# A change to a kernel

A Trainium2 kernel in raw Bass. Each change is traced through the code before it is run; then its result is given, and at the end why.

## The inputs

From the reference program:

~~~python
kernel_name = 'mk_flamingo_gated_d2_seqx_r8_8bfa4c'
~~~

The reference program's inputs, by name, type and shape:

~~~text
x: float32 [4, 256, 256]
ctx_512: float32 [4, 256, 64]
g_xattn: float32 [2]
g_ffn: float32 [2]
L0_xattn_W_k: float32 [64, 64]
L0_xattn_b_k: float32 [64]
L0_xattn_ln_gamma: float32 [256]
L0_xattn_ln_beta: float32 [256]
L0_ffn_gate_w: float32 [1024, 256]
L0_ffn_gate_b: float32 [1024]
L0_ffn_val_w: float32 [1024, 256]
L0_ffn_val_b: float32 [1024]
L0_ffn_out_w: float32 [256, 1024]
L0_ffn_out_b: float32 [256]
L1_xattn_Wq: float32 [2048, 256]
L1_xattn_w_kc_q: float32 [16, 128, 192]
L1_xattn_w_kc_kv: float32 [16, 128, 64]
L1_xattn_W_qr: float32 [16, 192, 64]
L1_xattn_W_kr: float32 [16, 64, 64]
L1_xattn_Wo: float32 [256, 2048]
L1_ffn_gating_w: float32 [256, 8]
L1_ffn_w1: float32 [8, 256, 1024]
L1_ffn_b1: float32 [8, 1024]
L1_ffn_w2: float32 [8, 1024, 256]
L1_ffn_b2: float32 [8, 256]
~~~

## The kernel

This version passes the check below. Parts that the changes do not touch are left out, as marked.

~~~python
from contextlib import ExitStack
import numpy as np
import concourse.bass as bass
from concourse import mybir
ALU = mybir.AluOpType
ACT = mybir.ActivationFunctionType
AX = mybir.AxisListType
F32 = mybir.dt.float32
F16 = mybir.dt.float16
BF16 = mybir.dt.bfloat16
U32 = mybir.dt.uint32
P = 128
B, S, D = 4, 256, 256
T = B * S
NT = T // P
TPB = S // P
KC = D // P
DC = 64
FH = 4 * D
NH, HK, DCQ = 16, 128, 192
HALF = DCQ // 2
G = 4
NG = NH // G
QT = G * HALF // P
NGB = B * NG
NHB = B * NH
NE, TOPK, EH = 8, 2, 1024
MH = EH // P
CAP = -(-T * TOPK * 5 // (NE * 4))
SLOTS = NE * CAP
W3 = CAP - 2 * P
RW = 2 * D + 2 * (1 + NE)
WS = 64.0
MAGIC = 12582912.0
PASSES = ((0, 0), (0, 1), (1, 0))
TURN = (0, 2, 1, 3)
def program(nc, A, out):
    ctx = ExitStack()
    with ctx:
        def sb(name, shape, dt=F32):
            return ctx.enter_context(nc.sbuf_tensor(name, shape, dt))
        def sem(name):
            return ctx.enter_context(nc.semaphore(name))
        def carve(arena, kb):
            at = [0]
            def take(shape, dt=F32):
                n = int(np.prod(shape)) * (4 if dt in (F32, U32) else 2) // 4
                a = arena[:, at[0]:at[0] + n]
                at[0] += n
                assert at[0] <= kb * 256, (at[0], kb)
                if dt != F32:
                    a = a.bitcast(dt)
                if len(shape) == 2:
                    a = a.rearrange("p (a b) -> p a b", a=shape[0])
                if len(shape) == 3:
                    a = a.rearrange("p (a b c) -> p a b c", a=shape[0], b=shape[1])
                return a
            return take
        psum = ctx.enter_context(nc.psum_tensor("psum", [P, 8 * 512], F32))
# ... lines 60 to 63 left out
        identf = sb("identf", [P, P])
        ident16 = sb("ident16", [P, P], F16)
        identb = sb("identb", [P, P], BF16)
        onesf = sb("onesf", [P, P])
# ... lines 68 to 80 left out
        yt_f = lp([KC, T])
        yth = yt_f[:, 0, :].bitcast(F16).rearrange("p (a b) -> p a b", a=KC)
        ytl = yt_f[:, 1, :].bitcast(F16).rearrange("p (a b) -> p a b", a=KC)
        m1 = [lp([KC, 2, NH * HALF], F16) for _ in range(2)]
        zq = lp([NH * D])
        zp = zq[:, 0:NG * 2 * 2 * P].rearrange("p (a b) -> p a b", a=NG * 2)
        nn = [lp([NH // 2, D], F16) for _ in range(2)]
        tabs = lp([2 * QT * 2 * S])
        cosq, sinq = [tabs[:, i * 2 * QT * S:(i + 1) * 2 * QT * S].rearrange("p (a b) -> p a b", a=QT) for i in range(2)]
        kvt = [lp([T], F16) for _ in range(2)]
        kvr = [lp([NT, DC], F16) for _ in range(2)]
        lw = sb("lw", [P, 34 * 256])
        se = sb("se", [P, 69 * 256])
# ... lines 94 to 125 left out
        rope = w2([QT, 512])
        qz = [w2([2, 512], F16) for _ in range(2)]
        e_sb = w2([2, 512])
        at = [w2([2, 512], F16) for _ in range(2)]
        cxn = w2([512])
        ct = [w2([512], F16) for _ in range(2)]
        kvdup = raw.rearrange("p a b -> p (a b)").rearrange("p (t j d) -> p t j d", t=NT, j=2)
        nmax = sb("nmax", [P, 2, TPB])
        esum = sb("esum", [P, 2, TPB, G])
        rsum = sb("rsum", [P, 2, TPB, G])
        kcos = sb("kcos", [P, TPB, DC])
        ksin = sb("ksin", [P, TPB, DC])
        s1 = carve(se, 69)
        r1 = s1([28 * 256])
        r2 = s1([20 * 256])
        gb_b = s1([FH])
        vb_b = s1([FH])
        ob_b = s1([D])
        gtern = s1([KC, FH], BF16)
        vtern = s1([KC, FH], BF16)
        otern = s1([FH // P, D], BF16)
        wraw = [r1[:, 2048 * i:2048 * (i + 1)] for i in range(3)]
        wq = zq.rearrange("p (a b) -> p a b", a=NH)
        kcq = tabs.rearrange("p (a b) -> p a b", a=NH)
        zl = r1[:, 0:4096].rearrange("p (a b) -> p a b", a=NG * 2 * 4)
        zr = r1[:, 4096:4096 + NG * 3 * P].rearrange("p (a b) -> p a b", a=NG)
        woT = r2[:, 0:4096].rearrange("p (a b) -> p a b", a=NH)
        kckv = r2[:, 4096:5120].rearrange("p (a b) -> p a b", a=NH)
        wabs = sb("wabs", [P, 3])
        gw = sb("gw", [P, 3])
        thr = sb("thr", [P, 3])
        nthr = sb("nthr", [P, 3])
        am = sb("am", [P, NT])
        qs = sb("qs", [P, NT])
        sgs = sb("sgs", [P, NT])
        svs = sb("svs", [P, NT])
        am2 = sb("am2", [P, NT])
        qs2 = sb("qs2", [P, NT])
        sos = sb("sos", [P, NT])
        s3 = carve(se, 69)
        eraw = s3([2, KC * EH])
        we = [[s3([2, KC * EH], F16) for _ in range(2)] for _ in range(2)]
        b2b = s3([NE, D])
        rows_w = s3([NT * RW // 2])
        rows = rows_w.bitcast(F16).rearrange("p (t c) -> p t c", t=NT)
        rows_u = rows_w.bitcast(U32).rearrange("p (t c) -> p t c", t=NT)
        rows_tok = rows_u[:, :, D]
        rows_wt = rows_w.rearrange("p (t c) -> p t c", t=NT)[:, :, D + 1:D + 1 + NE]
        yt4 = s3([KC, S])
        w3 = carve(lw, 34)
        slots_w = w3([3 * RW // 2])
        slots = slots_w.bitcast(F16).rearrange("p (i c) -> p i c", i=3)
        slots_u = slots_w.bitcast(U32).rearrange("p (i c) -> p i c", i=3)
        slots_tok = slots_u[:, :, D]
        slots_wt = slots_w.rearrange("p (i c) -> p i c", i=3)[:, :, D + 1:D + 1 + NE]
        bufT = w3([2, KC * CAP], F16)
        hs = [w3([MH, CAP], F16) for _ in range(2)]
        hr = w3([2, CAP])
        oe = w3([6, D])
        b2c = zq[:, NG * 2 * 2 * P:NG * 2 * 2 * P + NE * P].rearrange("p (e c) -> p e c", e=NE)
        b1s = sb("b1s", [P, NE * MH])
        b1w = sb("b1w", [P, NE * MH])
        gwt = sb("gwt", [P, KC, NE])
        trib = sb("trib", [P, P], BF16)
        onesb = sb("onesb", [P, P], BF16)
        iota8 = sb("iota8", [P, NE])
        spare = sb("spare", [P, 1])
        mx = sb("mx", [P, NT])
        el = sb("el", [P, NT, NE])
        es = sb("es", [P, NT])
        gates = sb("gates", [P, NT, NE])
        v8 = sb("v8", [P, NT, 8])
        i8 = sb("i8", [P, NT, 8], U32)
        idf = sb("idf", [P, NT, TOPK])
        oh = sb("oh", [P, NT, TOPK, NE])
        ohs = sb("ohs", [P, NT, NE], BF16)
        pr = sb("pr", [P, NT, TOPK, NE])
        pos = sb("pos", [P, NT, TOPK])
        val = sb("val", [P, NT, TOPK])
        base = sb("base", [P, NT, TOPK])
        sl = sb("sl", [P, NT, TOPK])
        sl2 = sb("sl2", [P, NT, TOPK])
        scat = sb("scat", [P, NT * TOPK], U32)
        wsel = sb("wsel", [P, NT, TOPK, NE])
        tokid = sb("tokid", [P, NT], U32)
        wslot = sb("wslot", [P, NE, 3])
        tslot = sb("tslot", [P, NE, 3], U32)
        thalf = sb("thalf", [P, NE])
        side = sb("side", [P, 1])
        ws = sb("ws", [P, NT])
        wn = sb("wn", [P, NT, TOPK])
        buf_d = nc.dram_tensor("dispatch", (SLOTS + P, RW // 2), U32).ap()
        x_v = A["x"].rearrange("b (h p) d -> p (b h) d", p=P)
        out_v = out[0:T, :].rearrange("(t p) d -> p t d", p=P)
        d_x, d_c, d_k, d_w, d_gb = sem("d_x"), sem("d_c"), sem("d_k"), sem("d_w"), sem("d_gb")
        d_n, d_m, d_z, d_t = sem("d_n"), sem("d_m"), sem("d_z"), sem("d_t")
        d_e, d_b, d_zero, d_scat, d_slot = sem("d_e"), sem("d_b"), sem("d_zero"), sem("d_scat"), sem("d_slot")
        d_add, d_out = [sem(f"d_add{i}") for i in range(6)], sem("d_out")
        c_dve, c_pool, c_act = sem("c_dve"), sem("c_pool"), sem("c_act")
        s_init = sem("s_init")
        s_stat, s_rstd, s_upd = sem("s_stat"), sem("s_rstd"), sem("s_upd")
        s_tanh = sem("s_tanh")
        p_kvT, a_kvT, p_kv, v_kv = sem("p_kvT"), sem("a_kvT"), sem("p_kv"), sem("v_kv")
        v_y0, p_yT0, a_yT0, p_oT, a_oT = sem("v_y0"), sem("p_yT0"), sem("a_yT0"), sem("p_oT"), sem("a_oT")
        p_sim, v_sst, g_srs, v_z, g_z, v_nm0, a_exp0 = (sem("p_sim"), sem("v_sst"), sem("g_srs"), sem("v_z"),
                                                       sem("g_z"), sem("v_nm0"), sem("a_exp0"))
        a_abs, p_abs, v_tern = sem("a_abs"), sem("p_abs"), sem("v_tern")
        v_q, p_qT, a_qT, p_gv, v_gv, a_silu = sem("v_q"), sem("p_qT"), sem("a_qT"), sem("p_gv"), sem("v_gv"), sem("a_silu")
        g_u, v_hq, p_hT, a_hT, p_fo, v_fo = sem("g_u"), sem("v_hq"), sem("p_hT"), sem("a_hT"), sem("p_fo"), sem("v_fo")
        v_qs2, a_rnd = sem("v_qs2"), sem("a_rnd")
        p_set, a_raws, a_set, g_set = sem("p_set"), sem("a_raws"), sem("a_set"), sem("g_set")
        v_y2, p_yT2, a_yT2, v_yT2 = sem("v_y2"), sem("p_yT2"), sem("a_yT2"), sem("v_yT2")
        v_kr, p_kr, a_kr, v_krl = sem("v_kr"), sem("p_kr"), sem("a_kr"), sem("v_krl")
        p_qb, v_t1, v_t2, g_rope = sem("p_qb"), sem("v_t1"), sem("v_t2"), sem("g_rope")
        p_qz, a_qz, v_qz = sem("p_qz"), sem("a_qz"), sem("v_qz")
        p_sc, v_max, a_exp, p_at, a_at, v_at, p_cx = (sem("p_sc"), sem("v_max"), sem("a_exp"), sem("p_at"),
                                                     sem("a_at"), sem("v_at"), sem("p_cx"))
        v_norm, p_ct, a_ct, v_ct, p_out = sem("v_norm"), sem("p_ct"), sem("a_ct"), sem("v_ct"), sem("p_out")
        v_y3, g_row, p_yT3, a_yT3, p_lg = sem("v_y3"), sem("g_row"), sem("p_yT3"), sem("a_yT3"), sem("p_lg")
        v_el, a_el, v_oh, p_pos, v_idx, v_meta = sem("v_el"), sem("a_el"), sem("v_oh"), sem("p_pos"), sem("v_idx"), sem("v_meta")
        a_we, v_we = sem("a_we"), sem("v_we")
        p_bT, a_bT, v_bT = sem("p_bT"), sem("a_bT"), sem("v_bT")
        p_h, a_h, v_h, g_h, p_oe, v_oe = sem("p_h"), sem("a_h"), sem("v_h"), sem("g_h"), sem("p_oe"), sem("v_oe")
        UD = 5 * FH // 8
        NCONST = 16 * 15
        KB = 3 * NG + NH // 2
        NSET = KB + 8
        def unit(u):
            if u >= 3 * NG:
                return bank[4 + u % 4][:, 0:D], st_sb[:, u % 2, 0:D], [n[:, u - 3 * NG, :] for n in nn]
            g, r = u // 3, u % 3
            bk, st = bank[4 + u % 4], st_sb[:, u % 2, :]
            if r < KC:
                bk, st = [x.rearrange("p (a b) -> p a b", a=2) for x in (bk, st)]
                return bk, st, [m[:, r, :, g * G * HALF:g * G * HALF + 2 * P] for m in m1]
            bk, st = [x.rearrange("p (a b c) -> p a b c", a=KC, b=2) for x in (bk, st)]
            return bk, st, [m[:, :, :, g * G * HALF + 2 * P:(g + 1) * G * HALF] for m in m1]
        def tiles_at(n):
            g, h = n // G, n % G
            return [c for c in {2: [QT * (g + 2)], 3: [QT * (g + 2) + 1, QT * (g + 2) + 2]}.get(h, []) if c < QT * NGB]
        def routed(n, at):
            return [n // NH - 1] if n >= NH and n % NH == at else []
        def tile_bank(c):
            return bank[(0, 1, 0)[c % QT]]
        def pair_of(b):
            return slice(TPB * b, TPB * b + TPB)
        block = ctx.enter_context(nc.Block())
        @block.sync
        def _(sp):
            for h in range(2):
                sp.dma_start(x_sb[:, 4 * h:4 * h + 4, :], x_v[:, 4 * h:4 * h + 4, :]).then_inc(d_x, 16)
            sp.dma_start(wraw[0].rearrange("p (a b) -> p a b", a=KC),
                         A["gate_wT"].rearrange("(a p) n -> p a n", p=P)).then_inc(d_w, 16)
            sp.wait_ge(d_w, 16)
            sp.dma_start(wraw[1].rearrange("p (a b) -> p a b", a=KC),
                         A["val_wT"].rearrange("(a p) n -> p a n", p=P)).then_inc(d_w, 16)
            sp.wait_ge(d_w, 32)
            sp.dma_start(wraw[2].rearrange("p (a b) -> p a b", a=FH // P),
                         A["out_wT"].rearrange("(a p) n -> p a n", p=P)).then_inc(d_w, 16)
            for dst, name in ((gb_b, "gate_b"), (vb_b, "val_b"), (ob_b, "out_b")):
                sp.dma_start(dst, A[name].partition_broadcast(P)).then_inc(d_gb, 16)
            sp.dma_start(wq, A["Wq"].rearrange("(h k) n -> k h n", k=P)).then_inc(d_m, 16)
            sp.dma_start(kcq, A["w_kc_q"].rearrange("h k n -> k h n")).then_inc(d_m, 16)
            sp.dma_start(woT, A["WoT"].rearrange("(h k) n -> k h n", k=P)).then_inc(d_n, 16)
            sp.dma_start(kckv, A["w_kc_kv"].rearrange("h k n -> k h n")).then_inc(d_n, 16)
            sp.wait_ge(v_tern, 3)
            sp.wait_ge(a_abs, 3)
            sp.dma_start(zl, A["ZL"].rearrange("a k n -> k a n")).then_inc(d_z, 16)
            sp.dma_start(zr, A["ZR"].rearrange("a k n -> k a n")).then_inc(d_z, 16)
            for i in range(SLOTS // (2 * CAP)):
                sp.dma_start(buf_d[2 * CAP * i:2 * CAP * (i + 1), :], A["empty"]).then_inc(d_zero, 16)
            sp.wait_ge(p_set, KB)
            sp.dma_start(cosq, A["cosq"]).then_inc(d_t, 16)
            sp.dma_start(sinq, A["sinq"]).then_inc(d_t, 16)
            sp.wait_ge(p_set, NSET)
            sp.wait_ge(v_fo, NT)
            sp.dma_start(b2b, A["b2"].partition_broadcast(P)).then_inc(d_b, 16)
            for j in range(2):
                sp.dma_start(b2c[j * W3:(j + 1) * W3], A["b2"][:, j * P:(j + 1) * P].partition_broadcast(W3)).then_inc(d_b, 16)
            def weights(e):
                if e >= 1:
                    sp.wait_ge(v_we, 4 * e)
                sp.dma_start(eraw[:, 0, :].rearrange("p (a b) -> p a b", a=KC),
                             A["w1"][e].rearrange("(a p) n -> p a n", p=P)).then_inc(d_e, 16)
                sp.dma_start(eraw[:, 1, :].rearrange("p (a b) -> p a b", a=MH),
                             A["w2"][e].rearrange("(a p) n -> p a n", p=P)).then_inc(d_e, 16)
            def dispatched(e):
                if e == 0:
                    sp.wait_ge(d_scat, 16 * NT * TOPK)
                else:
                    sp.wait_ge(p_bT, 2 * e)
                    sp.wait_ge(v_meta, e)
                sp.dma_start(slots_u[:, 0:2, :], buf_d[e * CAP:e * CAP + 2 * P, :].rearrange("(a p) c -> p a c", p=P))\
                    .then_inc(d_slot, 16)
                sp.dma_start(slots_u[0:W3, 2, :], buf_d[e * CAP + 2 * P:(e + 1) * CAP, :]).then_inc(d_slot, 16)
                sp.dma_start(slots_u[W3:2 * W3, 2, D:D + 1 + NE], buf_d[e * CAP + 2 * P:(e + 1) * CAP, D:D + 1 + NE])\
                    .then_inc(d_slot, 16)
            weights(0)
            weights(1)
            for b in range(B):
                sp.wait_ge(s_upd, 2 * NT + b + 1)
                if b == B - 1:
                    dispatched(0)
                sp.dma_start(out_v[:, pair_of(b), :], x_sb[:, pair_of(b), :]).then_inc(d_out, 16)
            for e in range(NE):
                if e + 1 < NE:
                    dispatched(e + 1)
                if e + 2 < NE:
                    weights(e + 2)
            sp.wait_ge(d_out, 16 * B)
            for r in range(6):
                sp.wait_ge(d_add[r], 16 * NE // 2)
        @block.gpsimd
        def _(pool):
            chain = [0]
            def link(ins):
                chain[0] += 1
                ins.then_inc(c_pool, 1)
                pool.wait_ge(c_pool, chain[0])
            nc.gpsimd.memset(onesf[:, :], 1.0).then_inc(s_init, 1)
            nc.gpsimd.memset(onesb[:, :], 1.0).then_inc(s_init, 1)
            nc.gpsimd.memset(mhalf[:, :], -0.5).then_inc(s_init, 1)
            nc.gpsimd.memset(magic[:, :], MAGIC).then_inc(s_init, 1)
            pool.wait_ge(s_init, 4)
            def inv_std(a, b, stat, src, ve, dst, eps):
                link(nc.gpsimd.tensor_scalar(ve[:, a:b], src[:, a:b, 1], eps, None, ALU.add))
                nc.gpsimd.tensor_tensor(dst[:, a:b], ve[:, a:b], mhalf[:, a:b], ALU.pow).then_inc(stat, 1)
            pool.wait_ge(s_stat, 1)
            inv_std(0, NT, s_rstd, mv, vareps, rstd, 1e-5)
            for s in range(B + 1):
                if s < B:
                    pool.wait_ge(v_sst, s + 1)
                    inv_std(TPB * s, TPB * s + TPB, g_srs, mv2, ve2, rstd2, 1e-6)
                if s >= 1:
                    b = s - 1
                    pool.wait_ge(v_z, b + 1)
                    if b == 0:
                        pool.wait_ge(d_k, 96)
                    zz = z_sb[:, TPB * b:TPB * b + TPB, :]
                    link(nc.gpsimd.tensor_tensor(zz, zz, gab.unsqueeze(1).broadcast_to([P, TPB, D]), ALU.mult))
                    nc.gpsimd.tensor_tensor(zz, zz, beb.unsqueeze(1).broadcast_to([P, TPB, D]), ALU.add)\
                        .then_inc(g_z, 1)
            def set_low(u):
                pool.wait_ge(a_set, u + 1)
                _, src, dst = unit(u)
                nc.gpsimd.tensor_tensor(dst[1], src, dst[0], ALU.subtract).then_inc(g_set, 1)
            for u in range(KB // 2):
                set_low(u)
            pool.wait_ge(s_stat, 2)
            inv_std(0, NT, s_rstd, mv, vareps, rstd, 1e-5)
            for u in range(KB // 2, KB):
                set_low(u)
            def rows_std(b):
                pool.wait_ge(s_stat, 3 + b)
                inv_std(TPB * b, TPB * b + TPB, s_rstd, mv, vareps, rstd, 1e-5)
            for t in range(NT):
                pool.wait_ge(a_silu, t + 1)
# ... lines 383 to 389 left out
            def rotate(c):
                pool.wait_ge(v_t2, 2 * c + 2)
                pool.wait_ge(v_t1, c + 1)
                if c >= QT:
                    pool.wait_ge(p_qz, c // QT)
                nc.gpsimd.tensor_tensor(rope[:, c % QT, :], t1[:, c % 2, :], t2[:, c % 2, :], ALU.add)\
                    .then_inc(g_rope, 1)
            def route_std(b):
                pool.wait_ge(s_stat, 3 + B + b)
                inv_std(TPB * b, TPB * b + TPB, s_rstd, mv, vareps, rstd, 1e-5)
            def route_rows(b):
                for t in (TPB * b, TPB * b + 1):
                    pool.wait_ge(v_y3, t + 1)
                    link(nc.gpsimd.tensor_copy(rows[:, t, 0:D], y_sb[:, t, :]))
                    nc.gpsimd.tensor_tensor(rows[:, t, D:2 * D], y_sb[:, t, :], rows[:, t, 0:D], ALU.subtract)\
                        .then_inc(g_row, 1)
            def route_out(b):
                pool.wait_ge(v_idx, b + 1)
                pool.wait_ge(g_row, TPB * (b + 1))
                if b == 0:
                    pool.wait_ge(d_zero, 16 * (SLOTS // (2 * CAP)))
                for i in range(TPB * TOPK * b, TPB * TOPK * (b + 1)):
                    nc.gpsimd.indirect_dma_start(
                        out=buf_d[:, :], out_offset=bass.IndirectOffsetOnAxis(ap=scat[:, i:i + 1], axis=0),
                        in_=rows_u[:, i // TOPK, :], in_offset=None).then_inc(d_scat, 16)
            for c in range(2 * QT):
                rotate(c)
# ... lines 417 to 428 left out
            def add_rows(e, i):
                k = 3 * e + i
                pool.wait_ge(v_oe, k + 1)
                if k == 0:
                    pool.wait_ge(d_out, 16 * B)
                if i == 0 and e >= 1:
                    for r in range(3):
                        pool.wait_ge(d_add[(3 * (e - 1) + r) % 6], 16 * ((e - 1) // 2 + 1))
                rows_out, d = (out[:, :], D) if i < 2 else (out.rearrange("t (j c) -> (t j) c", j=2), P)
                nc.gpsimd.indirect_dma_start(
                    out=rows_out, out_offset=bass.IndirectOffsetOnAxis(ap=tslot[:, e, i:i + 1], axis=0),
                    in_=oe[:, k % 6, 0:d], in_offset=None, compute_op=ALU.add).then_inc(d_add[k % 6], 16)
            for e in range(NE):
# ... lines 442 to 452 left out
        def _(act):
            A_ = nc.scalar.activation
# ... lines 455 to 460 left out
            act.dma_start(identf[:, :], A["identf"]).then_inc(d_c, 16)
            act.dma_start(ident16[:, :], A["ident16"]).then_inc(d_c, 16)
            act.dma_start(identb[:, :], A["identb"]).then_inc(d_c, 16)
            act.dma_start(gx[:, :], A["g_xattn"].partition_broadcast(P)).then_inc(d_c, 16)
# ... lines 465 to 511 left out
            def key_side(u):
                act.wait_ge(p_set, KB + u + 1)
                A_(zp[:, u, :], bank[7][:, 0:2 * P], ACT.Copy)\
                    .then_inc(a_set, 1)
            for s in range(NT + 2):
                for t in ([0, 1] if s == 0 else [s + 1] if s + 1 < NT else []):
                    act.wait_ge(p_qT, t + 1)
                    if t >= 2:
# ... lines 520 to 543 left out
            def qz_high(g):
                act.wait_ge(p_qz, g + 1)
                if g >= 2:
                    act.wait_ge(p_sc, G * (g - 1))
                A_(qz[0][:, g % 2, :].rearrange("p (a b) -> p a b", a=2), qz_ps, ACT.Copy).then_inc(a_qz, 1)
            def exps(n):
                g, h = n // G, n % G
                act.wait_ge(v_max, n + 1)
                if n >= 2:
                    act.wait_ge(p_at, n - 1)
                if h == 0 and g >= 2:
                    act.wait_ge(v_norm, g - 1)
                for st in range(TPB):
                    A_(e_sb[:, n % 2, st * S:(st + 1) * S], bank[3 + n % 2][:, st * S:(st + 1) * S], ACT.Exp,
                       bias=nmax[:, n % 2, st:st + 1], accum_out=esum[:, g % 2, st, TURN[h]:TURN[h] + 1]).then_inc(a_exp, 1)
            def at_high(n):
                act.wait_ge(p_at, n + 1)
                if n >= 2:
                    act.wait_ge(p_cx, n - 1)
                A_(at[0][:, n % 2, :], bank[5][:, :], ACT.Copy).then_inc(a_at, 1)
            def ct_high(g):
                act.wait_ge(p_ct, g + 1)
                if g >= 1:
                    act.wait_ge(p_out, g)
                A_(ct[0], bank[2][:, :], ACT.Copy).then_inc(a_ct, 1)
            def split_high(k):
                e, q = k // 4, k % 4
                act.wait_ge(d_e, 32 * (e + 1))
                if e >= 2:
                    act.wait_ge(p_oe, 3 * (e - 1))
                A_(we[q // 2][0][:, e % 2, (q % 2) * EH:(q % 2 + 1) * EH],
                   eraw[:, q // 2, (q % 2) * EH:(q % 2 + 1) * EH], ACT.Copy, scale=WS).then_inc(a_we, 1)
            def route_turned(b):
                act.wait_ge(p_yT3, b + 1)
                if b >= 1:
                    act.wait_ge(p_lg, b)
                A_(yt4, bank[0][:, :].rearrange("p (a b) -> p a b", a=KC), ACT.Copy).then_inc(a_yT3, 1)
            def route_exp(b):
                act.wait_ge(v_el, b + 1)
                A_(el[:, pair_of(b), :], el[:, pair_of(b), :], ACT.Exp).then_inc(a_el, 1)
# ... lines 584 to 603 left out
            def rows_high(e):
                act.wait_ge(p_bT, 2 * e + 1)
                if e >= 1:
                    act.wait_ge(p_h, MH * e)
                A_(bufT[:, 0, :], bank[0][:, :].bitcast(F16)[:, 0:KC * CAP], ACT.Copy).then_inc(a_bT, 1)
            rows_high(0)
            for e in range(NE):
                for m in range(MH):
                    n = e * MH + m
                    act.wait_ge(p_h, n + 1)
                    if m == 0 and e >= 1:
                        act.wait_ge(p_oe, 3 * e)
                    A_(hs[0][:, m, :], bank[2 + n % 3][:, 0:CAP], ACT.Relu, bias=b1w[:, n:n + 1]).then_inc(a_h, 1)
                if e + 1 < NE:
                    rows_high(e + 1)
# ... lines 619 to 621 left out
        def _(dve):
            V = nc.vector
            chain = [0]
            def link(ins):
                chain[0] += 1
                ins.then_inc(c_dve, 1)
                dve.wait_ge(c_dve, chain[0])
            def normed(t, sig):
                V.tensor_scalar(y_sb[:, t, :], x_sb[:, t, :], mv[:, t, 0:1], rstd[:, t:t + 1],
                                ALU.subtract, ALU.mult).then_inc(sig, 1)
            def all_stats(k):
                for t in range(NT):
                    ins = V.bn_stats(stats[:, t, :], x_sb[:, t, :])
                link(ins)
                for t in range(NT):
                    ins = V.bn_aggr(mv[:, t, :], stats[:, t, :])
                ins.then_inc(s_stat, 1)
                dve.wait_ge(s_rstd, k)
# ... lines 640 to 647 left out
            def ternary(i, dst):
                if i == 0:
                    dve.wait_ge(p_abs, 1)
                    link(V.tensor_scalar(gw[:, :], bank[3][:, 0:3], 1.0 / (FH * D), 1e-5, ALU.mult, ALU.max))
                    V.tensor_scalar(thr[:, :], gw[:, :], 0.5, None, ALU.mult)
                    link(V.tensor_scalar(nthr[:, :], gw[:, :], -0.5, None, ALU.mult))
                link(V.tensor_scalar(dst, wraw[i], nthr[:, i:i + 1], None, ALU.is_lt))
                V.scalar_tensor_tensor(dst, wraw[i], thr[:, i:i + 1], dst, ALU.is_gt, ALU.subtract)\
                    .then_inc(v_tern, 1)
# ... lines 657 to 721 left out
            def stats_of(b):
                for t in (TPB * b, TPB * b + 1):
                    ins = V.bn_stats(stats[:, t, :], x_sb[:, t, :])
                link(ins)
                for t in (TPB * b, TPB * b + 1):
                    ins = V.bn_aggr(mv[:, t, :], stats[:, t, :])
                ins.then_inc(s_stat, 1)
            def norm_rows(b):
                dve.wait_ge(s_rstd, 3 + b)
                for t in (TPB * b, TPB * b + 1):
                    normed(t, v_y2)
# ... lines 733 to 797 left out
            def turn(c):
                dve.wait_ge(p_qb, c + 1)
                if c >= 2:
                    dve.wait_ge(g_rope, c - 1)
                r = tile_bank(c).rearrange("p (h s) -> p h s", h=2)
                sn = sinq[:, c % QT, :].rearrange("p (h s) -> p h s", h=2)
                o = t2[:, c % 2, :].rearrange("p (h s) -> p h s", h=2)
                V.tensor_tensor(o[:, 0, :], r[:, 1, :], sn[:, 0, :], ALU.mult).then_inc(v_t2, 1)
                V.tensor_tensor(o[:, 1, :], r[:, 0, :], sn[:, 1, :], ALU.mult).then_inc(v_t2, 1)
                V.tensor_tensor(t1[:, c % 2, :], tile_bank(c)[:, :], cosq[:, c % QT, :], ALU.mult).then_inc(v_t1, 1)
            def qz_low(g):
                dve.wait_ge(a_qz, g + 1)
                hi, lo = [q[:, g % 2, :].rearrange("p (a b) -> p a b", a=2) for q in qz]
                V.tensor_tensor(lo, qz_ps, hi, ALU.subtract).then_inc(v_qz, 1)
            def maxima(n):
                dve.wait_ge(p_sc, n + 1)
                if n >= 2:
                    dve.wait_ge(a_exp, TPB * (n - 1))
                V.tensor_reduce(nmax[:, n % 2, :], bank[3 + n % 2][:, :].rearrange("p (a b) -> p a b", a=TPB),
                                AX.X, ALU.max, negate=True).then_inc(v_max, 1)
            def at_low(n):
                dve.wait_ge(a_at, n + 1)
                V.tensor_tensor(at[1][:, n % 2, :], bank[5][:, :], at[0][:, n % 2, :], ALU.subtract).then_inc(v_at, 1)
            def norm(g):
                dve.wait_ge(a_exp, TPB * G * (g + 1))
                rs = rsum[:, g % 2].rearrange("p a b -> p (a b)")
                link(V.reciprocal(rs, esum[:, g % 2].rearrange("p a b -> p (a b)")))
                dve.wait_ge(p_cx, G * (g + 1))
                if g >= 1:
                    dve.wait_ge(p_ct, g)
                V.tensor_tensor(cxn.rearrange("p (a b) -> p a b", b=DC),
                                bank[6][:, :].rearrange("p (a b) -> p a b", b=DC),
                                rs.unsqueeze(2).broadcast_to([P, TPB * G, DC]), ALU.mult).then_inc(v_norm, 1)
            def ct_low(g):
                dve.wait_ge(a_ct, g + 1)
                V.tensor_tensor(ct[1], bank[2][:, :], ct[0], ALU.subtract).then_inc(v_ct, 1)
            def update(b):
                dve.wait_ge(p_out, NG * (b + 1))
                ts = slice(TPB * b, TPB * b + TPB)
                V.scalar_tensor_tensor(x_sb[:, ts, :], bank[7][:, :].rearrange("p (a b) -> p a b", a=TPB), tgx1[:, 0:1],
                                       x_sb[:, ts, :], ALU.mult, ALU.add).then_inc(s_upd, 1)
            def split_low(k):
                e, q = k // 4, k % 4
                part = slice((q % 2) * EH, (q % 2 + 1) * EH)
                dve.wait_ge(a_we, k + 1)
                V.scalar_tensor_tensor(we[q // 2][1][:, e % 2, part], eraw[:, q // 2, part], WS,
                                       we[q // 2][0][:, e % 2, part], ALU.mult, ALU.subtract).then_inc(v_we, 1)
            def route_stats(b):
                dve.wait_ge(s_upd, 2 * NT + b + 1)
                stats_of(b)
            def route_norm(b):
                dve.wait_ge(s_rstd, 3 + B + b)
                for t in (TPB * b, TPB * b + 1):
                    normed(t, v_y3)
            def route_logits(b):
                ts = pair_of(b)
                dve.wait_ge(p_lg, b + 1)
                lg = bank[0][:, 0:TPB * NE].rearrange("p (a b) -> p a b", a=TPB)
                link(V.tensor_reduce(mx[:, ts], lg, AX.X, ALU.max))
                V.tensor_tensor(el[:, ts, :], lg, mx[:, ts].unsqueeze(2).broadcast_to([P, TPB, NE]), ALU.subtract)\
                    .then_inc(v_el, 1)
# ... lines 859 to 889 left out
            def route_place(b):
# ... lines 891 to 897 left out
                link(V.tensor_reduce(pos[:, ts, :], pr[:, ts, :, :], AX.X, ALU.add))
                V.tensor_scalar(val[:, ts, :], pos[:, ts, :], float(CAP), None, ALU.is_lt)
                link(V.tensor_scalar(base[:, ts, :], idf[:, ts, :], float(CAP), None, ALU.mult))
                link(V.tensor_tensor(sl[:, ts, :], pos[:, ts, :], base[:, ts, :], ALU.add))
                link(V.scalar_tensor_tensor(sl2[:, ts, :], sl[:, ts, :], spare[:, 0:1], val[:, ts, :],
# ... lines 903 to 909 left out
                    qz_low(0)
            maxima(0)
            maxima(1)
            for n in range(NHB):
                g, h = n // G, n % G
                if n % 2 == 1 and n + 1 < NHB:
                    maxima(n + 1)
                at_low(n)
                if h == 0 and g >= 1:
                    norm(g - 1)
                if n % 2 == 1 and n + 2 < NHB:
                    maxima(n + 2)
                for c in tiles_at(n):
                    turn(c)
                if h == 1 and g + 1 < NGB:
                    qz_low(g + 1)
                if h == 2 and g >= 1:
                    ct_low(g - 1)
                if h == 3 and g >= 1 and g % NG == 0:
                    update(g // NG - 1)
                if n in (24, 28, 32, 36):
                    split_low((n - 24) // 4)
                for b in routed(n, 3):
                    route_stats(b)
                for b in routed(n, 4):
                    route_norm(b)
                for b in routed(n, 9):
                    route_logits(b)
                for b in routed(n, 11):
                    route_pick(b)
                for b in routed(n, 13):
                    route_place(b)
            norm(NGB - 1)
            ct_low(NGB - 1)
            update(B - 1)
            V.tensor_scalar(b1w[:, :], b1s[:, :], WS, None, ALU.mult)
            route_stats(B - 1)
            route_norm(B - 1)
            route_logits(B - 1)
            route_pick(B - 1)
            route_place(B - 1)
            dve.wait_ge(d_b, 48)
            def rows_low(e):
                dve.wait_ge(p_bT, 2 * e + 2)
                if e >= 1:
                    dve.wait_ge(p_h, MH * e)
                V.tensor_copy(bufT[:, 1, :], bank[1][:, :].bitcast(F16)[:, 0:KC * CAP]).then_inc(v_bT, 1)
            def slot_meta(e):
                dve.wait_ge(d_slot, 48 * (e + 1))
                V.tensor_copy(wslot[:, e, :], slots_wt[:, :, e])
                link(V.tensor_copy(thalf[:, e:e + 1], slots_tok[:, 2:3]))
                link(V.tensor_scalar(thalf[:, e:e + 1], thalf[:, e:e + 1], 2.0, side[:, 0:1], ALU.mult, ALU.add))
                V.tensor_copy(tslot[:, e, 2:3], thalf[:, e:e + 1])
                V.tensor_copy(tslot[:, e, 0:2], slots_tok[:, 0:2]).then_inc(v_meta, 1)
            rows_low(0)
            slot_meta(0)
            for e in range(NE):
                for m in range(MH):
                    n = e * MH + m
                    dve.wait_ge(a_h, n + 1)
                    if n >= 2:
                        dve.wait_ge(g_h, n - 1)
                    V.tensor_scalar(hr[:, n % 2, :], bank[2 + n % 3][:, 0:CAP], b1w[:, n:n + 1], 0.0, ALU.add, ALU.max)\
                        .then_inc(v_h, 1)
                if e + 1 < NE:
                    rows_low(e + 1)
                    slot_meta(e + 1)
                    for q in range(4):
                        split_low(4 * (e + 1) + q)
                for i in range(3):
                    k = 3 * e + i
                    d, bias = (D, b2b) if i < 2 else (P, b2c)
                    dve.wait_ge(p_oe, k + 1)
                    if k >= 6:
                        dve.wait_ge(d_add[k % 6], 16 * (k // 6))
                    link(V.scalar_tensor_tensor(oe[:, k % 6, 0:d], bank[5 + i][:, 0:d], 1.0 / (WS * WS), bias[:, e, :],
                                                ALU.mult, ALU.add))
                    V.tensor_scalar(oe[:, k % 6, 0:d], oe[:, k % 6, 0:d], wslot[:, e, i:i + 1], None, ALU.mult)\
                        .then_inc(v_oe, 1)
        @block.tensor
        def _(pe):
            M = nc.tensor.matmul
            TR = nc.tensor.transpose
            pe.wait_ge(d_k, 96)
            for i in range(2):
                M(bank[i][0:DC, :], wkT[0:DC, :], ctxT[0:DC, 512 * i:512 * i + 512], start=True, stop=True)\
                    .then_inc(p_kvT, 1)
            for t in range(NT):
                ins = M(bank[2][:, t * DC:(t + 1) * DC], ctxT[0:DC, t * P:(t + 1) * P], wkT[0:DC, :],
                        start=True, stop=True)
            ins.then_inc(p_kv, 1)
            pe.wait_ge(d_c, NCONST)
            for s in range(B + 1):
                if s < B:
                    pe.wait_ge(v_y0, TPB * (s + 1))
                    if s >= 2:
                        pe.wait_ge(a_yT0, s - 1)
                    for it in range(TPB):
                        for jc in range(KC):
                            ins = TR(bank[4 + s % 2][:, jc * S + it * P:jc * S + (it + 1) * P],
                                     y_sb[:, TPB * s + it, jc * P:(jc + 1) * P], identf[:, :])
                    ins.then_inc(p_yT0, 1)
# ... lines 1012 to 1036 left out
            for u in range(KB):
# ... lines 1038 to 1048 left out
                elif u % 3 < KC:
                    kc = u % 3
                    for hh in range(G):
                        h = u // 3 * G + hh
                        ins = M(bk.rearrange("p (a b) -> p a b", a=2)[:, :, hh * DC:(hh + 1) * DC],
                                wq[:, h, kc * P:(kc + 1) * P],
                                kcq[:, h, :].rearrange("p (a b) -> p a b", a=2)[:, :, 0:DC], start=True, stop=True)
                else:
                    for kc in range(KC):
                        for hh in range(G):
                            h, at32 = u // 3 * G + hh, 32 * (0, 2, 1, 3)[hh]
                            ins = M(bk.rearrange("p (a b c) -> p a b c", a=KC, b=2)[:, kc, :, at32:at32 + 32],
                                    wq[:, h, kc * P:(kc + 1) * P],
                                    kcq[:, h, :].rearrange("p (a b) -> p a b", a=2)[:, :, DC:HALF],
                                    start=True, stop=True)
                ins.then_inc(p_set, 1)
            def key_side(u):
                if u == 0:
                    pe.wait_ge(d_z, 32)
                pe.wait_ge(a_set, KB + u)
                g = u // 2
                for j in range(2):
                    M(bank[7][:, j * DC:(j + 1) * DC], zl[:, 4 * u + j, :], zr[:, g, j * DC:(j + 1) * DC],
                      start=True, stop=True)
                for j in range(2):
                    ins = M(bank[7][:, P:2 * P], zl[:, 4 * u + 2 + j, :], zr[:, g, (1 + j) * P:(2 + j) * P],
                            start=(j == 0), stop=(j == 1))
                ins.then_inc(p_set, 1)
            def turn_q(t):
                pe.wait_ge(v_q, t + 1)
                if t >= 1:
                    pe.wait_ge(a_qT, t)
                for kc in range(KC):
                    ins = TR(bank[0][:, 0:P].bitcast(BF16)[:, kc * P:(kc + 1) * P], q_sb[:, t, kc * P:(kc + 1) * P],
                             identb[:, :])
                ins.then_inc(p_qT, 1)
            for s in range(NT + 2):
# ... lines 1086 to 1090 left out
                if s < NT:
# ... lines 1092 to 1096 left out
                    for w, o in ((vtern, 3), (gtern, 1)):
                        for i in range(2):
                            for kc in range(KC):
                                ins = M(bank[o + i][:, :], qT[:, s % 2, kc * P:(kc + 1) * P],
                                        w[:, kc, 512 * i:512 * i + 512], start=(kc == 0), stop=(kc == KC - 1))
                    ins.then_inc(p_gv, 1)
                    if s + 1 < NT:
# ... lines 1104 to 1121 left out
            for b in range(B):
# ... lines 1123 to 1127 left out
                for it in range(TPB):
                    for kc in range(KC):
                        ins = TR(bank[b % 2][:, kc * S + it * P:kc * S + (it + 1) * P],
                                 y_sb[:, TPB * b + it, kc * P:(kc + 1) * P], identf[:, :])
                ins.then_inc(p_yT2, 1)
            pe.wait_ge(v_kr, 2)
# ... lines 1134 to 1138 left out
            def queries(c):
# ... lines 1140 to 1150 left out
                for half in range(2):
                    n = 0
                    for a, w in PASSES:
                        for kc in range(KC):
                            ins = M(tile_bank(c)[:, half * S:(half + 1) * S], m1[w][:, kc, half, col:col + P],
                                    (yth, ytl)[a][:, kc, b * S:(b + 1) * S], start=(n == 0), stop=(n == 5))
                            n += 1
                ins.then_inc(p_qb, 1)
# ... lines 1159 to 1203 left out
            def turn_scores(n):
                pe.wait_ge(a_exp, TPB * (n + 1))
                if n >= 1:
                    pe.wait_ge(v_at, n)
                for st in range(TPB):
                    for lt in range(TPB):
                        ins = TR(bank[5][:, lt * S + st * P:lt * S + (st + 1) * P],
                                 e_sb[:, n % 2, st * S + lt * P:st * S + (lt + 1) * P], identf[:, :])
                ins.then_inc(p_at, 1)
# ... lines 1213 to 1227 left out
            def turn_context(g):
                pe.wait_ge(v_norm, g + 1)
                pe.wait_ge(v_qz, min(g + 3, NGB))
                for st in range(TPB):
                    for pair in range(2):
                        ins = TR(bank[2][:, pair * S + st * P:pair * S + (st + 1) * P],
                                 cxn[:, st * S + pair * P:st * S + (pair + 1) * P], identf[:, :])
                ins.then_inc(p_ct, 1)
# ... lines 1236 to 1249 left out
            def route_turn(b):
                pe.wait_ge(v_y3, TPB * (b + 1))
                pe.wait_ge(v_t1, min(QT * (NG * (b + 1) + 3), QT * NGB))
                for it in range(TPB):
                    for kc in range(KC):
                        ins = TR(bank[0][:, kc * S + it * P:kc * S + (it + 1) * P],
                                 y_sb[:, TPB * b + it, kc * P:(kc + 1) * P], identf[:, :])
                ins.then_inc(p_yT3, 1)
            def route_logits(b):
                pe.wait_ge(a_yT3, b + 1)
                pe.wait_ge(v_t1, min(QT * (NG * (b + 1) + 4), QT * NGB))
                for t in range(TPB):
                    for kc in range(KC):
                        ins = M(bank[0][:, t * NE:(t + 1) * NE], yt4[:, kc, t * P:(t + 1) * P], gwt[:, kc, :],
                                start=(kc == 0), stop=(kc == KC - 1))
                ins.then_inc(p_lg, 1)
            def route_count(b):
                pe.wait_ge(v_oh, b + 1)
                pe.wait_ge(v_t1, min(QT * (NG * (b + 1) + 5), QT * NGB))
                oh2 = ohs[:, :, :].rearrange("p a b -> p (a b)")
                t0 = TPB * b
                M(bank[0][:, 0:TPB * NE], trib[:, :], oh2[:, t0 * NE:(t0 + TPB) * NE], start=True, stop=False,
                  skip_group_check=True)
                for j in range(t0):
                    M(bank[0][:, 0:TPB * NE], onesb[:, :], oh2[:, j * NE:(j + TPB) * NE], start=False, stop=False,
                      skip_group_check=True)
                M(bank[0][:, NE:2 * NE], onesb[:, :], oh2[:, 0:NE], start=False, stop=True,
                  skip_group_check=True).then_inc(p_pos, 1)
            for g in range(2):
                for c in range(QT * g, QT * g + QT):
                    queries(c)
                if g == 0:
                    latent(0)
            scores(0)
            for n in range(NHB):
                g, h = n // G, n % G
                if n % 2 == 1 and n + 1 < NHB:
                    scores((n + 1) // 2)
                turn_scores(n)
                if n >= 1:
                    context(n - 1)
                for b in routed(n, 6):
                    pe.wait_ge(a_yT3, b + 1)
                for b in routed(n, 10):
                    pe.wait_ge(v_el, b + 1)
                for b in routed(n, 14):
                    pe.wait_ge(v_idx, b + 1)
                for c in tiles_at(n):
                    queries(c)
                if h == 1 and g + 1 < NGB:
                    latent(g + 1)
                if h == 2 and g >= 1:
                    turn_context(g - 1)
                if h == 3 and g >= 1:
                    project(g - 1)
                for b in routed(n, 5):
                    route_turn(b)
                for b in routed(n, 8):
                    route_logits(b)
                for b in routed(n, 12):
                    route_count(b)
            context(NHB - 1)
            turn_context(NGB - 1)
            project(NGB - 1)
            route_turn(B - 1)
            route_logits(B - 1)
            route_count(B - 1)
            def turn_rows(e):
                pe.wait_ge(d_slot, 48 * (e + 1))
                if e == 0:
                    pe.wait_ge(v_idx, B)
                if e >= 1:
                    pe.wait_ge(a_bT, e)
                    pe.wait_ge(v_bT, e)
                for part in range(2):
                    o = bank[part][:, :].bitcast(F16)
                    for kc in range(KC):
                        for i in range(3):
                            w = min(P, CAP - P * i)
                            ins = TR(o[:, kc * CAP + i * P:kc * CAP + i * P + w],
                                     slots[0:w, i, part * D + kc * P:part * D + (kc + 1) * P], ident16[0:w, 0:w])
                    ins.then_inc(p_bT, 1)
            turn_rows(0)
            for e in range(NE):
                pe.wait_ge(a_bT, e + 1)
                pe.wait_ge(v_bT, e + 1)
                pe.wait_ge(v_we, 4 * (e + 1))
                for m in range(MH):
                    n = e * MH + m
                    if n >= 3:
                        pe.wait_ge(v_h, n - 2)
                    k = 0
                    for a, w in PASSES:
                        for kc in range(KC):
                            ins = M(bank[2 + n % 3][:, 0:CAP], we[0][w][:, e % 2, kc * EH + m * P:kc * EH + (m + 1) * P],
                                    bufT[:, a, kc * CAP:(kc + 1) * CAP], start=(k == 0), stop=(k == 5))
                            k += 1
                    ins.then_inc(p_h, 1)
                if e + 1 < NE:
                    turn_rows(e + 1)
                if e >= 1:
                    pe.wait_ge(v_oe, 3 * e)
                for i in range(2):
                    for m in range(MH):
                        if i == 0:
                            pe.wait_ge(g_h, e * MH + m + 1)
                        for k, (a, w) in enumerate(PASSES):
                            ins = M(bank[5 + i][:, 0:D], hs[a][:, m, i * P:(i + 1) * P],
                                    we[1][w][:, e % 2, m * D:(m + 1) * D],
                                    start=(m == 0 and k == 0), stop=(m == MH - 1 and k == 2))
                    ins.then_inc(p_oe, 1)
                for m in range(MH):
                    for k, (a, w) in enumerate(PASSES):
                        for j in range(2):
                            ins = M(bank[7][j * W3:(j + 1) * W3, 0:P], hs[a][:, m, 2 * P:CAP],
                                    we[1][w][:, e % 2, m * D + j * P:m * D + (j + 1) * P],
                                    start=(m == 0 and k == 0), stop=(m == MH - 1 and k == 2), skip_group_check=True)
                ins.then_inc(p_oe, 1)
def tables():
    def rot(length, dim):
        inv = (1.0 / np.float32(10000.0) ** (np.arange(0, dim, 2, dtype=np.float32) / np.float32(dim))).astype(np.float32)
        f = np.arange(length, dtype=np.float32)[:, None] * inv[None, :]
        return np.repeat(np.sin(f), 2, axis=-1), np.repeat(np.cos(f), 2, axis=-1)
    sin, cos = rot(S, DCQ)
    sign = np.where(np.arange(DCQ) < HALF, -1.0, 1.0).astype(np.float32)
    sin = sin * sign
    at = np.concatenate([np.arange(2 * P) % DC, DC + np.arange(P) % (HALF - DC)])
    both = [np.stack([t[:, at].T, t[:, at + HALF].T], axis=1) for t in (cos, sin)]
    cosq, sinq = [(b.reshape(QT, P, 2 * S).transpose(1, 0, 2) / np.float32(WS)).astype(np.float32) for b in both]
    ks, kc = rot(S, DC)
    ks = ks * np.where(np.arange(DC) < DC // 2, -1.0, 1.0).astype(np.float32)
    kcos, ksin = [t.reshape(TPB, P, DC).transpose(1, 0, 2).astype(np.float32) for t in (kc, ks)]
    eye = np.eye(P, dtype=np.float32)
    empty = np.zeros((2 * CAP, RW // 2), np.uint32)
    empty[:, D] = T + np.arange(2 * CAP) % CAP
    return {
        "cosq": cosq, "sinq": sinq, "kcos": kcos, "ksin": ksin, "identf": eye, "ident16": eye.astype(np.float16),
        "identb": eye.astype(mybir.dt.np(BF16)), "trib": np.triu(np.ones((P, P), np.float32), 1).astype(mybir.dt.np(BF16)),
        "spare": SLOTS + np.arange(P, dtype=np.float32).reshape(P, 1), "side": (np.arange(P) // W3).astype(np.float32).reshape(P, 1),
        "tokid": np.arange(T, dtype=np.uint32).reshape(NT, P).T, "empty": empty,
        "iota8": np.tile(np.arange(NE, dtype=np.float32), (P, 1)),
    }
def kernel(**inputs):
# ... lines 1393 to 1422 left out
    for name, v in arrays.items():
        v = np.ascontiguousarray(v)
        feeds[f"in_{name}"] = v
        aps[name] = nc.dram_tensor(f"in_{name}", v.shape, mybir.dt.from_np(v.dtype), kind="ExternalInput").ap()
    out = nc.dram_tensor("out_x", (T + CAP, D), F32, kind="ExternalOutput").ap()
# ... lines 1428 to 1431 left out
~~~

## The check

Each version is built for the chip and then run in the instruction-level simulator with its race detector on. The run must end, and the outputs must be finite and agree with the reference within bounds. A version can fail by a data race, a semaphore race, a deadlock, NaN or inf, wrong values, a read of memory that it has not written, or a refusal by the build. The simulator fills memory that was never written with NaN and refuses most reads of bytes that still belong to an earlier tile.

## Change 1, to the kernel above

~~~diff
--- before.py
+++ after.py
@@ -173,11 +173,11 @@
         rows_wt = rows_w.rearrange("p (t c) -> p t c", t=NT)[:, :, D + 1:D + 1 + NE]
         yt4 = s3([KC, S])
         w3 = carve(lw, 34)
-        slots_w = w3([3 * RW // 2])
-        slots = slots_w.bitcast(F16).rearrange("p (i c) -> p i c", i=3)
-        slots_u = slots_w.bitcast(U32).rearrange("p (i c) -> p i c", i=3)
-        slots_tok = slots_u[:, :, D]
-        slots_wt = slots_w.rearrange("p (i c) -> p i c", i=3)[:, :, D + 1:D + 1 + NE]
+        slots_w = w3([2 * 3 * RW // 2])
+        slots = slots_w.bitcast(F16).rearrange("p (r i c) -> p r i c", r=2, i=3)
+        slots_u = slots_w.bitcast(U32).rearrange("p (r i c) -> p r i c", r=2, i=3)
+        slots_tok = slots_u[:, :, :, D]
+        slots_wt = slots_w.rearrange("p (r i c) -> p r i c", r=2, i=3)[:, :, :, D + 1:D + 1 + NE]
         bufT = w3([2, KC * CAP], F16)
         hs = [w3([MH, CAP], F16) for _ in range(2)]
         hr = w3([2, CAP])
@@ -312,13 +312,13 @@
             def dispatched(e):
                 if e == 0:
                     sp.wait_ge(d_scat, 16 * NT * TOPK)
-                else:
-                    sp.wait_ge(p_bT, 2 * e)
-                    sp.wait_ge(v_meta, e)
-                sp.dma_start(slots_u[:, 0:2, :], buf_d[e * CAP:e * CAP + 2 * P, :].rearrange("(a p) c -> p a c", p=P))\
+                elif e >= 2:
+                    sp.wait_ge(p_bT, 2 * (e - 1))
+                    sp.wait_ge(v_meta, e - 1)
+                sp.dma_start(slots_u[:, e % 2, 0:2, :], buf_d[e * CAP:e * CAP + 2 * P, :].rearrange("(a p) c -> p a c", p=P))\
                     .then_inc(d_slot, 16)
-                sp.dma_start(slots_u[0:W3, 2, :], buf_d[e * CAP + 2 * P:(e + 1) * CAP, :]).then_inc(d_slot, 16)
-                sp.dma_start(slots_u[W3:2 * W3, 2, D:D + 1 + NE], buf_d[e * CAP + 2 * P:(e + 1) * CAP, D:D + 1 + NE])\
+                sp.dma_start(slots_u[0:W3, e % 2, 2, :], buf_d[e * CAP + 2 * P:(e + 1) * CAP, :]).then_inc(d_slot, 16)
+                sp.dma_start(slots_u[W3:2 * W3, e % 2, 2, D:D + 1 + NE], buf_d[e * CAP + 2 * P:(e + 1) * CAP, D:D + 1 + NE])\
                     .then_inc(d_slot, 16)
             weights(0)
             weights(1)
@@ -326,11 +326,11 @@
                 sp.wait_ge(s_upd, 2 * NT + b + 1)
                 if b == B - 1:
                     dispatched(0)
+                    dispatched(1)
                 sp.dma_start(out_v[:, pair_of(b), :], x_sb[:, pair_of(b), :]).then_inc(d_out, 16)
             for e in range(NE):
-                if e + 1 < NE:
-                    dispatched(e + 1)
                 if e + 2 < NE:
+                    dispatched(e + 2)
                     weights(e + 2)
             sp.wait_ge(d_out, 16 * B)
             for r in range(6):
@@ -956,11 +956,11 @@
                 V.tensor_copy(bufT[:, 1, :], bank[1][:, :].bitcast(F16)[:, 0:KC * CAP]).then_inc(v_bT, 1)
             def slot_meta(e):
                 dve.wait_ge(d_slot, 48 * (e + 1))
-                V.tensor_copy(wslot[:, e, :], slots_wt[:, :, e])
-                link(V.tensor_copy(thalf[:, e:e + 1], slots_tok[:, 2:3]))
+                V.tensor_copy(wslot[:, e, :], slots_wt[:, e % 2, :, e])
+                link(V.tensor_copy(thalf[:, e:e + 1], slots_tok[:, e % 2, 2:3]))
                 link(V.tensor_scalar(thalf[:, e:e + 1], thalf[:, e:e + 1], 2.0, side[:, 0:1], ALU.mult, ALU.add))
                 V.tensor_copy(tslot[:, e, 2:3], thalf[:, e:e + 1])
-                V.tensor_copy(tslot[:, e, 0:2], slots_tok[:, 0:2]).then_inc(v_meta, 1)
+                V.tensor_copy(tslot[:, e, 0:2], slots_tok[:, e % 2, 0:2]).then_inc(v_meta, 1)
             rows_low(0)
             slot_meta(0)
             for e in range(NE):
@@ -1327,7 +1327,7 @@
                         for i in range(3):
                             w = min(P, CAP - P * i)
                             ins = TR(o[:, kc * CAP + i * P:kc * CAP + i * P + w],
-                                     slots[0:w, i, part * D + kc * P:part * D + (kc + 1) * P], ident16[0:w, 0:w])
+                                     slots[0:w, e % 2, i, part * D + kc * P:part * D + (kc + 1) * P], ident16[0:w, 0:w])
                     ins.then_inc(p_bT, 1)
             turn_rows(0)
             for e in range(NE):
~~~

### Trace

1. Hunks in order.
 - `slots_w` doubles to `2 * 3 * RW // 2` words. The views gain a ring axis `r` of 2, and `bufT`, `hs`, `hr`, `oe` move up in arena `lw`.
 - `dispatched(e)`: for e >= 2 it waits `p_bT` 2(e-1) and `v_meta` e-1. For e == 1 it has no wait. Its destinations use `e % 2`.
 - At b == B-1 the sync queue issues `dispatched(0)` and `dispatched(1)` in a row. The later loop issues `dispatched(e + 2)` then `weights(e + 2)`.
 - `slot_meta` reads `slots_wt[:, e % 2, :, e]` and `slots_tok[:, e % 2, ...]`.
 - `turn_rows` reads `slots[0:w, e % 2, i, ...]`.
 - The `d_slot` waits stay at `48 * (e + 1)`.

2. Space. CAP = 1024*2*5/32 = 320, W3 = 64, RW = 512 + 18 = 530. `slots_w` is 1590 words, `bufT` 640, `hs` 2 × 1280, `hr` 640, `oe` 1536. The sum is 6966 words, against 34*256 = 8704. The `assert` in `take` holds, with 1738 words spare.

3. Shapes. 1590 words seen as F16 are 3180 = 2*3*530. As U32 or F32 they are 1590 = 2*3*265. Column D = 256 holds the token, and columns 257 to 264 hold the weights, inside 265. `slots_u[:, e % 2, 0:2, :]` is [128, 2, 265], matching the rearranged 256 DRAM rows. `slots_u[0:64, e % 2, 2, :]` matches the 64 remaining rows. The four-axis rearrange splits only the free dimension, so partitions still come from dim 0 alone.

4. Are all bytes that are read also written, in each ring half? `slots_tok[:, r, 2:3]` and `slots_wt[:, r, :, e]` touch all 128 partitions of chunk 2. The second DMA writes partitions 0 to 63 and the third writes 64 to 127 in columns D to D+8. `turn_rows` with i == 2 reads only w = min(128, 64) = 64 partitions, which the second DMA fills. Reader and writer use the same `e % 2`, so coverage is complete once the DMAs have landed.

5. Does the new half of `slots`, words 795 to 1589 of `lw`, hit older contents? SP passes `sp.wait_ge(s_upd, 2 * NT + b + 1)` with b = 3 first. That comes from `update(3)`, which waits `p_out` 16, the final projection. The attention work whose buffers could share the arena is finished by then. `dispatched(1)` sits behind the same wait in SP's program. The line that carves that phase's buffers is left out, so no more is claimed. `dispatched(1)` also follows the full `d_scat` wait of `dispatched(0)`, so its DRAM rows have been scattered.

6. Could SP block? In the loop, e = 0 gives `dispatched(2)`: `p_bT` >= 2 and `v_meta` >= 1, met by `turn_rows(0)` and `slot_meta(0)`. Then `weights(2)` waits `v_we` 8, from `split_low(4..7)` in DVE's e = 0 trip. That follows `slot_meta(1)`, which needs `d_slot` 96, already issued by `dispatched(1)`. Middle trip e = 3: `dispatched(5)` waits `p_bT` 8 and `v_meta` 4, with experts 0 to 3 consumed. Last trip e = 5: `dispatched(7)` waits `p_bT` 12 and `v_meta` 6. All eight experts are loaded, and no cycle appears.

7. Overwrite of a ring half: `dispatched(2)` refills half 0 after both PE parts of expert 0 (`p_bT` 2) and after `v_meta` 1. The `v_meta` increment rides the last tensor_copy of `slot_meta(0)`. Does it cover the first one, the `wslot` copy? Two `link` calls follow that copy, so earlier DVE work precedes the final copy, as in the original protocol. The reuse distance is therefore sound.

8. Does `d_slot` still identify which expert has landed? Before the change, `dispatched(1)` began with `p_bT` >= 2 and `v_meta` >= 1. Both come from consumers that had themselves passed `d_slot` >= 48. So at most three DMAs were outstanding and 48 could only be their complete sum.

9. After the change, the three transfers of expert 0 and the three of expert 1 are issued back to back, with no wait between them, on one semaphore. The total to come is 96. PE executes `pe.wait_ge(d_slot, 48 * (e + 1))` at e = 0, that is 48, and DVE does the same in `slot_meta(0)`. Do the first 48 units have to belong to expert 0? The Trainium skill's DMA page says that each SDMA engine finishes independently, that completion is not FIFO per issuing engine, and that two in-flight DMAs sharing one semaphore let the wait pass early. It asks for one semaphore per in-flight slot.

10. A concrete case: the [128, 2, 265] transfer of expert 0 is the largest, at 2120 bytes per partition. The third transfer of each expert moves only 36 bytes on each of 64 partitions. If 8 of the 16 SDMA engines have posted for none of the six transfers and the other 8 have posted for all six, the count reaches 48. PE then transposes `slots[0:128, 0, 0, ...]` while the first transfer is still writing. `slot_meta(0)` can read tokens equally early.

11. Does another wait order the readers? `turn_rows(0)` also has `pe.wait_ge(v_idx, B)`, which concerns indices computed before the scatter, not these loads. `rows_low(0)` waits `p_bT` 2, which only follows PE. Nothing separates the increments of expert 0 from those of expert 1. The same overlap recurs later: `dispatched(2)` can be issued while expert 1's loads are pending, since its waits concern expert 0 only. The wait for 96 is then ambiguous too.

12. Do other shared semaphores tolerate this in the same way? `d_w` has an explicit wait between its transfers. `weights(1)` waits `v_we` 4, whose producers follow `d_e` 32. Both keep a single stage in flight for each staged wait, which `d_slot` no longer does.

13. Weighing: space, shapes, coverage, ring reuse and progress all hold. The fault is the staged wait at 48, which increments from either expert's loads can satisfy. The detector should meet it at the first `d_slot` wait, on every schedule, as an ambiguous wait. The unordered read of `slots` is its consequence, and stale values would only be possible. The forecast is a semaphore race.

Verdict before the run: it fails with a semaphore race (chance of passing: 4 in 100).

### Result

The version failed with a semaphore race.

~~~text
SemaphoreRace: PE (I-7204) waits for semaphore $113 d_slot >= 48, which can be met by SP (I-95) (incremented it to 16), SP (I-96) (incremented it to 32), SP (I-97) (incremented it to 48) and also by SP (I-98) (incremented it to 64), SP (I-99) (incremented it to 80), SP (I-100) (incremented it to 96): on hardware the wait may pass after either.
~~~

## Trying a fix

Step 9 found it. I-95 to I-97 are the loads of `dispatched(0)`, up to 48; I-98 to I-100 are those of `dispatched(1)`, up to 96. PE's I-7204 is the `d_slot >= 48` wait of `turn_rows(0)`. Each ring half needs its own semaphore, in `slot_meta` too.

~~~diff
--- before.py
+++ after.py
@@ -220,5 +220,6 @@
         d_x, d_c, d_k, d_w, d_gb = sem("d_x"), sem("d_c"), sem("d_k"), sem("d_w"), sem("d_gb")
         d_n, d_m, d_z, d_t = sem("d_n"), sem("d_m"), sem("d_z"), sem("d_t")
-        d_e, d_b, d_zero, d_scat, d_slot = sem("d_e"), sem("d_b"), sem("d_zero"), sem("d_scat"), sem("d_slot")
+        d_e, d_b, d_zero, d_scat = sem("d_e"), sem("d_b"), sem("d_zero"), sem("d_scat")
+        d_slot = [sem(f"d_slot{i}") for i in range(2)]
         d_add, d_out = [sem(f"d_add{i}") for i in range(6)], sem("d_out")
         c_dve, c_pool, c_act = sem("c_dve"), sem("c_pool"), sem("c_act")
@@ -317,8 +318,8 @@
                     sp.wait_ge(v_meta, e - 1)
                 sp.dma_start(slots_u[:, e % 2, 0:2, :], buf_d[e * CAP:e * CAP + 2 * P, :].rearrange("(a p) c -> p a c", p=P))\
-                    .then_inc(d_slot, 16)
-                sp.dma_start(slots_u[0:W3, e % 2, 2, :], buf_d[e * CAP + 2 * P:(e + 1) * CAP, :]).then_inc(d_slot, 16)
+                    .then_inc(d_slot[e % 2], 16)
+                sp.dma_start(slots_u[0:W3, e % 2, 2, :], buf_d[e * CAP + 2 * P:(e + 1) * CAP, :]).then_inc(d_slot[e % 2], 16)
                 sp.dma_start(slots_u[W3:2 * W3, e % 2, 2, D:D + 1 + NE], buf_d[e * CAP + 2 * P:(e + 1) * CAP, D:D + 1 + NE])\
-                    .then_inc(d_slot, 16)
+                    .then_inc(d_slot[e % 2], 16)
             weights(0)
             weights(1)
@@ -956,5 +957,5 @@
                 V.tensor_copy(bufT[:, 1, :], bank[1][:, :].bitcast(F16)[:, 0:KC * CAP]).then_inc(v_bT, 1)
             def slot_meta(e):
-                dve.wait_ge(d_slot, 48 * (e + 1))
+                dve.wait_ge(d_slot[e % 2], 48 * (e // 2 + 1))
                 V.tensor_copy(wslot[:, e, :], slots_wt[:, e % 2, :, e])
                 link(V.tensor_copy(thalf[:, e:e + 1], slots_tok[:, e % 2, 2:3]))
@@ -1316,5 +1317,5 @@
             route_count(B - 1)
             def turn_rows(e):
-                pe.wait_ge(d_slot, 48 * (e + 1))
+                pe.wait_ge(d_slot[e % 2], 48 * (e // 2 + 1))
                 if e == 0:
                     pe.wait_ge(v_idx, B)
~~~

Each half now counts 48 per expert, reaching 192 after four. The refill for expert e waits `p_bT` 2(e-1) and `v_meta` e-1, so its increments follow both readers' waits for expert e-2. The wait graph between engines is otherwise unchanged. One more semaphore is used. The remaining risks are a left-out use of `d_slot` and a data race in the moved `lw` buffers, whose older occupants are partly left out; both look unlikely. Chance of passing: 90 in 100.

The patched version passed the check.

The pass confirms that two semaphores with waits of `48 * (e // 2 + 1)` close the race, and that no second fault hid behind it in the check; the patched version was not run on a chip. It cures the fault, adds no wait, and keeps both the ring and the prefetch, at the price of one more semaphore. The forecast's doubt about left-out uses of `d_slot` and left-out `lw` buffers was a guess, and neither risk showed.

## Why change 1 failed

The deciding rule is in the Trainium skill's DMA page: engines post their increments independently, and two in-flight DMAs on one semaphore can satisfy a wait early. An increment that a wait does not count is safe when it is ordered after that wait, or after the increments that the wait counts; the increments of `dispatched(1)` were ordered after neither. Before the change, `sp.wait_ge(p_bT, 2 * e)` and `sp.wait_ge(v_meta, e)` ordered them after the wait.

A run on a chip could go wrong: PE or DVE could read `slots` before expert 0's rows land. The page reports stale reads from this pattern on trn2; for this kernel, not run.

The trace in hindsight. Steps 8, 9 and 11 decided it and hold: the bound of three outstanding DMAs before the change, the wait for 48 against 96 units to come, and the lack of any other wait that orders the readers.

Step 12 holds on recount too: `act.wait_ge(d_e, 32 * (e + 1))` precedes each copy in `split_high`, so `v_we` 4 follows `d_e` 32. The space sum of 6966 and the ring counts also recount correctly.

Step 5 left open the carving of `lw`, which is partly left out. The patched version keeps that layout and passed, which settles the overlap for the check. The early count of step 10 remains an example that was not run.

To carry over. When loads that were held back by consumer waits become a two-deep prefetch, check that every increment that a staged wait does not count is ordered after that wait or after the increments that it counts. Where one is not, add such an order, or give each slot its own semaphore and refill the slot only after its readers have passed their waits.
